# Step schedule of the DLRM kernel re-woven across segments, with the high half of each layer output moved from ScalarE to VectorE

A Trainium2 kernel in raw Bass, reviewed for correctness before it was run.

## The reference

~~~python
import numpy as np
import jax
import jax.numpy as jnp
def _softmax(x, axis=-1):
    return jax.nn.softmax(x, axis=axis)
def _gelu(x):
    return jax.nn.gelu(x, approximate=True)
def _silu(x):
    return jax.nn.silu(x)
def _sigmoid(x):
    return jax.nn.sigmoid(x)
def _layernorm(x, axis=-1, eps=1e-05):
    m = jnp.mean(x, axis=axis, keepdims=True)
    v = jnp.var(x, axis=axis, keepdims=True)
    return (x - m) / jnp.sqrt(v + eps)
def _scatter_add(tgt, idx, src, axis=0):
    return tgt.at[idx].add(src)
def _segment_sum(src, seg, n):
    return jax.ops.segment_sum(src, seg, n)
kernel_name = 'mk_rec_standalone_d1_rec_r8_401c7f'
def setup_inputs(seed: int=0):
    np.random.seed(seed)
    _w = jnp.asarray
    def _rec_inputs():
        import jax
        import jax.numpy as jnp
        _rk = jax.random.key(seed)
        r_numerical_input = -0.00338568 + 1.0005 * jax.random.normal(jax.random.fold_in(_rk, 1), (2048, 13), jnp.float32)
        r_categorical_inputs = jnp.stack([jax.random.randint(jax.random.fold_in(jax.random.fold_in(_rk, 2), 0), (2048,), 2, 12500, jnp.int32), jax.random.randint(jax.random.fold_in(jax.random.fold_in(_rk, 2), 1), (2048,), 1, 99999, jnp.int32), jax.random.randint(jax.random.fold_in(jax.random.fold_in(_rk, 2), 2), (2048,), 0, 12500, jnp.int32), jax.random.randint(jax.random.fold_in(jax.random.fold_in(_rk, 2), 3), (2048,), 5, 12500, jnp.int32), jax.random.randint(jax.random.fold_in(jax.random.fold_in(_rk, 2), 4), (2048,), 20, 99993, jnp.int32), jax.random.randint(jax.random.fold_in(jax.random.fold_in(_rk, 2), 5), (2048,), 0, 99993, jnp.int32), jax.random.randint(jax.random.fold_in(jax.random.fold_in(_rk, 2), 6), (2048,), 2, 99999, jnp.int32), jax.random.randint(jax.random.fold_in(jax.random.fold_in(_rk, 2), 7), (2048,), 2, 99995, jnp.int32), jax.random.randint(jax.random.fold_in(jax.random.fold_in(_rk, 2), 8), (2048,), 0, 99999, jnp.int32), jax.random.randint(jax.random.fold_in(jax.random.fold_in(_rk, 2), 9), (2048,), 2, 99986, jnp.int32), jax.random.randint(jax.random.fold_in(jax.random.fold_in(_rk, 2), 10), (2048,), 4, 99999, jnp.int32), jax.random.randint(jax.random.fold_in(jax.random.fold_in(_rk, 2), 11), (2048,), 15, 99999, jnp.int32), jax.random.randint(jax.random.fold_in(jax.random.fold_in(_rk, 2), 12), (2048,), 0, 99989, jnp.int32), jax.random.randint(jax.random.fold_in(jax.random.fold_in(_rk, 2), 13), (2048,), 5, 99990, jnp.int32), jax.random.randint(jax.random.fold_in(jax.random.fold_in(_rk, 2), 14), (2048,), 2, 99996, jnp.int32), jax.random.randint(jax.random.fold_in(jax.random.fold_in(_rk, 2), 15), (2048,), 3, 99994, jnp.int32), jax.random.randint(jax.random.fold_in(jax.random.fold_in(_rk, 2), 16), (2048,), 0, 99998, jnp.int32), jax.random.randint(jax.random.fold_in(jax.random.fold_in(_rk, 2), 17), (2048,), 13, 99998, jnp.int32), jax.random.randint(jax.random.fold_in(jax.random.fold_in(_rk, 2), 18), (2048,), 10, 12498, jnp.int32), jax.random.randint(jax.random.fold_in(jax.random.fold_in(_rk, 2), 19), (2048,), 0, 99999, jnp.int32), jax.random.randint(jax.random.fold_in(jax.random.fold_in(_rk, 2), 20), (2048,), 0, 99995, jnp.int32), jax.random.randint(jax.random.fold_in(jax.random.fold_in(_rk, 2), 21), (2048,), 1, 99998, jnp.int32), jax.random.randint(jax.random.fold_in(jax.random.fold_in(_rk, 2), 22), (2048,), 1, 99997, jnp.int32), jax.random.randint(jax.random.fold_in(jax.random.fold_in(_rk, 2), 23), (2048,), 2, 99989, jnp.int32), jax.random.randint(jax.random.fold_in(jax.random.fold_in(_rk, 2), 24), (2048,), 6, 12500, jnp.int32), jax.random.randint(jax.random.fold_in(jax.random.fold_in(_rk, 2), 25), (2048,), 2, 99995, jnp.int32)], axis=1)
        return (r_numerical_input, r_categorical_inputs)
    r_numerical_input, r_categorical_inputs = _rec_inputs()
    def _L0_rec_setup():
        import jax, jax.numpy as jnp
        import numpy as np
        B = 2048
        NUM_DENSE = 13
        NUM_TABLES = 26
        VOCAB = 12500
        D = 128
        BOT = [512, 256, 128]
        TOP = [1024, 1024, 512, 256, 1]
        TOP_IN = 27 * 26 // 2 + D + 1
        def _linear_params(key, fan_in, fan_out):
            kw, kb = jax.random.split(key)
            w = jax.random.normal(kw, (fan_out, fan_in), jnp.float32) * np.sqrt(2.0 / (fan_in + fan_out))
            b = jax.random.normal(kb, (fan_out,), jnp.float32) * np.sqrt(1.0 / fan_out)
            return (w, b)
        def _dlrm_forward(numerical_input, categorical_inputs, emb_tables, bot_params, top_params):
            x = numerical_input
            for w, b in bot_params:
                x = jax.nn.relu(x @ w.T + b)
            bottom = x
            emb = jax.vmap(lambda tbl, idx: tbl[idx])(emb_tables, categorical_inputs.T)
            concat = jnp.concatenate([bottom[:, None, :], jnp.transpose(emb, (1, 0, 2))], axis=1)
            inter = jnp.einsum('bnd,bmd->bnm', concat, concat)
            ti, tj = jnp.tril_indices(NUM_TABLES + 1, -1)
            inter_flat = inter[:, ti, tj]
            pad = jnp.zeros((numerical_input.shape[0], 1), dtype=bottom.dtype)
            y = jnp.concatenate([bottom, inter_flat, pad], axis=1)
            for w, b in top_params[:-1]:
                y = jax.nn.relu(y @ w.T + b)
            w, b = top_params[-1]
            return y @ w.T + b
        key = jax.random.key(seed)
        ks = jax.random.split(key, 16)
        numerical_input = jax.random.normal(ks[0], (B, NUM_DENSE), jnp.float32)
        categorical_inputs = jax.random.randint(ks[1], (B, NUM_TABLES), 0, VOCAB, jnp.int64 if jax.config.jax_enable_x64 else jnp.int32)
        bound = np.sqrt(1.0 / VOCAB)
        emb_tables = jax.random.uniform(ks[2], (NUM_TABLES, VOCAB, D), jnp.float32, -bound, bound)
        bw0, bb0 = _linear_params(ks[3], NUM_DENSE, BOT[0])
        bw1, bb1 = _linear_params(ks[4], BOT[0], BOT[1])
        bw2, bb2 = _linear_params(ks[5], BOT[1], BOT[2])
        tw0, tb0 = _linear_params(ks[6], TOP_IN, TOP[0])
        tw0 = tw0.at[:, -1].set(0.0)
        tw1, tb1 = _linear_params(ks[7], TOP[0], TOP[1])
        tw2, tb2 = _linear_params(ks[8], TOP[1], TOP[2])
        tw3, tb3 = _linear_params(ks[9], TOP[2], TOP[3])
        tw4, tb4 = _linear_params(ks[10], TOP[3], TOP[4])
        return dict(numerical_input=numerical_input, categorical_inputs=categorical_inputs, emb_tables=emb_tables, bw0=bw0, bb0=bb0, bw1=bw1, bb1=bb1, bw2=bw2, bb2=bb2, tw0=tw0, tb0=tb0, tw1=tw1, tb1=tb1, tw2=tw2, tb2=tb2, tw3=tw3, tb3=tb3, tw4=tw4, tb4=tb4)
    _L0_rec_all = _L0_rec_setup()
    _L0_rec_in = {k: v for k, v in _L0_rec_all.items() if k in ('emb_tables', 'bw0', 'bb0', 'bw1', 'bb1', 'bw2', 'bb2', 'tw0', 'tb0', 'tw1', 'tb1', 'tw2', 'tb2', 'tw3', 'tb3', 'tw4', 'tb4')}
    del _L0_rec_all
    return {'r_numerical_input': r_numerical_input, 'r_categorical_inputs': r_categorical_inputs, 'L0_rec_emb_tables': _L0_rec_in['emb_tables'], 'L0_rec_bw0': _L0_rec_in['bw0'], 'L0_rec_bb0': _L0_rec_in['bb0'], 'L0_rec_bw1': _L0_rec_in['bw1'], 'L0_rec_bb1': _L0_rec_in['bb1'], 'L0_rec_bw2': _L0_rec_in['bw2'], 'L0_rec_bb2': _L0_rec_in['bb2'], 'L0_rec_tw0': _L0_rec_in['tw0'], 'L0_rec_tb0': _L0_rec_in['tb0'], 'L0_rec_tw1': _L0_rec_in['tw1'], 'L0_rec_tb1': _L0_rec_in['tb1'], 'L0_rec_tw2': _L0_rec_in['tw2'], 'L0_rec_tb2': _L0_rec_in['tb2'], 'L0_rec_tw3': _L0_rec_in['tw3'], 'L0_rec_tb3': _L0_rec_in['tb3'], 'L0_rec_tw4': _L0_rec_in['tw4'], 'L0_rec_tb4': _L0_rec_in['tb4']}
def reference(r_numerical_input, r_categorical_inputs, L0_rec_emb_tables, L0_rec_bw0, L0_rec_bb0, L0_rec_bw1, L0_rec_bb1, L0_rec_bw2, L0_rec_bb2, L0_rec_tw0, L0_rec_tb0, L0_rec_tw1, L0_rec_tb1, L0_rec_tw2, L0_rec_tb2, L0_rec_tw3, L0_rec_tb3, L0_rec_tw4, L0_rec_tb4):
    import jax
    import jax.numpy as jnp
    def _L0_rec_ref(numerical_input, categorical_inputs, emb_tables, bw0, bb0, bw1, bb1, bw2, bb2, tw0, tb0, tw1, tb1, tw2, tb2, tw3, tb3, tw4, tb4):
        import jax, jax.numpy as jnp
        import numpy as np
        B = 2048
        NUM_DENSE = 13
        NUM_TABLES = 26
        VOCAB = 12500
        D = 128
        BOT = [512, 256, 128]
        TOP = [1024, 1024, 512, 256, 1]
        TOP_IN = 27 * 26 // 2 + D + 1
        def _linear_params(key, fan_in, fan_out):
            kw, kb = jax.random.split(key)
            w = jax.random.normal(kw, (fan_out, fan_in), jnp.float32) * np.sqrt(2.0 / (fan_in + fan_out))
            b = jax.random.normal(kb, (fan_out,), jnp.float32) * np.sqrt(1.0 / fan_out)
            return (w, b)
        def _dlrm_forward(numerical_input, categorical_inputs, emb_tables, bot_params, top_params):
            x = numerical_input
            for w, b in bot_params:
                x = jax.nn.relu(x @ w.T + b)
            bottom = x
            emb = jax.vmap(lambda tbl, idx: tbl[idx])(emb_tables, categorical_inputs.T)
            concat = jnp.concatenate([bottom[:, None, :], jnp.transpose(emb, (1, 0, 2))], axis=1)
            inter = jnp.einsum('bnd,bmd->bnm', concat, concat)
            ti, tj = jnp.tril_indices(NUM_TABLES + 1, -1)
            inter_flat = inter[:, ti, tj]
            pad = jnp.zeros((numerical_input.shape[0], 1), dtype=bottom.dtype)
            y = jnp.concatenate([bottom, inter_flat, pad], axis=1)
            for w, b in top_params[:-1]:
                y = jax.nn.relu(y @ w.T + b)
            w, b = top_params[-1]
            return y @ w.T + b
        bot = [(bw0, bb0), (bw1, bb1), (bw2, bb2)]
        top = [(tw0, tb0), (tw1, tb1), (tw2, tb2), (tw3, tb3), (tw4, tb4)]
        return _dlrm_forward(numerical_input, categorical_inputs, emb_tables, bot, top)
    y = _L0_rec_ref(r_numerical_input, r_categorical_inputs, L0_rec_emb_tables, L0_rec_bw0, L0_rec_bb0, L0_rec_bw1, L0_rec_bb1, L0_rec_bw2, L0_rec_bb2, L0_rec_tw0, L0_rec_tb0, L0_rec_tw1, L0_rec_tb1, L0_rec_tw2, L0_rec_tb2, L0_rec_tw3, L0_rec_tb3, L0_rec_tw4, L0_rec_tb4)
    return y
_drawn_inputs = setup_inputs
def setup_inputs(seed=0):
    import zlib
    import numpy as np
    out = dict(_drawn_inputs(seed))
    spreads = {}
    factors = {}
    for name, (base, spread) in spreads.items():
        noise = np.random.default_rng([zlib.crc32(name.encode()), seed]).standard_normal(out[name].shape)
        drawn = base * np.exp(spread * noise) if base else spread * noise
        out[name] = jnp.asarray(drawn.astype(out[name].dtype))
    for name, factor in factors.items():
        out[name] = (out[name] * factor).astype(out[name].dtype)
    return out
~~~

## The kernel before

This version passed the check below.

~~~python
from contextlib import ExitStack
import concourse.bass as bass
from concourse import mybir
ALU = mybir.AluOpType
ACT = mybir.ActivationFunctionType
F32 = mybir.dt.float32
F32R = mybir.dt.float32r
I32 = mybir.dt.int32
P = 128
BATCH = 2048
TILE = 512
TILES = BATCH // TILE
SEG_UNITS = [2, 2, 4, 4, 4]
SEGS = len(SEG_UNITS)
LOOP = (2, 4)
UNITS = BATCH // P
FIRST_UNIT = [sum(SEG_UNITS[:s]) for s in range(SEGS)]
WIDE = [P * n for n in SEG_UNITS]
BASE = [P * n for n in FIRST_UNIT]
TABLES = 26
VOCAB = 12500
D = 128
ITEMS = TABLES + 1
ITEM_PITCH = 32
PAIRS = ITEMS * (ITEMS - 1) // 2
TOP_IN = D + PAIRS + 1
DENSE = 13
S = 4
GRAM_M = (S - 1) * ITEM_PITCH + ITEMS
COLS = ITEMS - 1
CHUNK = 4
CHUNKS = -(-TABLES // CHUNK)
WIDTH = [min(CHUNK, TABLES - CHUNK * k) for k in range(CHUNKS)]
GRAMS = 4
FWDS = -(-COLS // CHUNK)
PAIR_TILES = 3
PAIR_ROWS = [P, P, PAIRS + 1 - 2 * P]
BOT_SIZES = [512, 256, 128]
BOT_BLOCKS = 7
NB = TILES * BOT_BLOCKS
BOT_SPLIT = 6
L0, L1, L2, L3, L4 = 0, 8, 16, 20, 22
BLOCKS = 24
STREAM = 12
RAW_HEAD = 10
RAWC = 1024
def pair_at(n):
    return sum(ITEMS - 1 - i for i in range(n))
def unit_segment(U):
    return max(s for s in range(SEGS) if FIRST_UNIT[s] <= U)
def top_blocks(seg):
    return BLOCKS if WIDE[seg] == TILE else BLOCKS - 1
def front_steps(seg):
    steps, late = [], []
    for U in range(FIRST_UNIT[seg], FIRST_UNIT[seg] + SEG_UNITS[seg]):
        for k in range(CHUNKS):
            steps.append(("chunk", U, k))
            if late and k in (1, 2, 4, 5):
                steps.append(late.pop(0))
        late = [("gram", U, h) for h in range(GRAMS)]
    return steps + late
def fwd_steps(seg, a, b):
    return [("fwd", seg, f) for f in range(a, b)]
def back_steps(seg):
    return [("back", seg, k) for k in range(PAIR_TILES)] + [("x0", seg)]
def weave(blocks, front, lead):
    cost = [1 if b[2] < L1 else 2 for b in blocks]
    whole, done, put = len(front), 0, lead
    steps = front[:lead]
    for b, c in zip(blocks, cost):
        steps.append(b)
        done += c
        upto = lead + round((whole - lead) * done / sum(cost))
        steps += front[put:upto]
        put = upto
    return steps
def head_schedule():
    def first(t, b):
        return [("bottom", t, b)] if t < TILES else []
    bottoms = [("bottom", 0, b) for b in range(4)]
    for t in range(TILES):
        bottoms += [("bottom", t, 4)] + first(t + 1, 0) + first(t + 1, 1)
        bottoms += [("bottom", t, 5)] + first(t + 1, 2) + first(t + 1, 3) + [("bottom", t, 6)]
    at = {("bottom", 0, 3): [("raw", 3), ("pads",)], ("bottom", 0, 4): [("raw", 4)], ("bottom", 0, 6): [("raw", 5)],
          ("bottom", 1, 6): [("raw", 6)], ("bottom", 2, 4): [("raw", 7)], ("bottom", 2, 6): [("raw", 8)],
          ("bottom", 3, 4): [("raw", 9)]}
    front = front_steps(0)
    steps = [("raw", r) for r in range(3)]
    for i, b in enumerate(bottoms):
        steps.append(b)
        steps += at.get(b, [])
        if i >= 10 and i % 2 == 0:
            steps.append(front.pop(0))
    steps += [("split", 0, 0), ("split", 0, 1)] + front
    return steps + fwd_steps(0, 0, FWDS) + back_steps(0)
def segment_schedule(seg):
    blocks = [("block", seg, b) for b in range(top_blocks(seg))]
    nxt = seg + 1 if seg + 1 < SEGS else None
    front = front_steps(nxt) if nxt else []
    steps = weave(blocks[:L3 - 2], front, 3 if nxt else 0)
    if nxt:
        steps += [blocks[18]] + fwd_steps(nxt, 0, 2) + [blocks[19]] + fwd_steps(nxt, 2, 4)
        steps += [blocks[20]] + fwd_steps(nxt, 4, 6) + [blocks[21]] + fwd_steps(nxt, 6, FWDS)
        steps += [blocks[22]] + back_steps(nxt) + blocks[23:]
    else:
        steps += blocks[18:]
    out = []
    for st in steps:
        out.append(st)
        if st[0] == "block" and L1 <= st[2] < L3:
            k = st[2] - L1 + 2
            if k < STREAM:
                out.append(("split", seg, k))
            elif nxt:
                out.append(("split", nxt, k - STREAM))
    return out
SCHEDULE = [head_schedule()] + [segment_schedule(s) for s in range(SEGS)]
def emptied_by(step):
    if step[0] == "chunk":
        return "D" if (CHUNKS * (step[1] % 4) + step[2]) % 3 == 2 else "A"
    if step[0] == "fwd":
        return "A" if step[2] % 3 == 1 else "D"
    return "B"
def number_steps():
    tp_at, tp_a, tp_d, blk_at, split_at = {}, {}, {}, {}, {}
    a = d = 0
    for st in (st for part in SCHEDULE for st in part):
        if st[0] in ("chunk", "fwd", "back"):
            tp_at[st] = len(tp_at) + 1
            a += emptied_by(st) in "AB"
            d += emptied_by(st) in "DB"
            tp_a[tp_at[st]], tp_d[tp_at[st]] = a, d
        elif st[0] in ("bottom", "block"):
            blk_at[st] = len(blk_at) + 1
            if st[2] < (BOT_SPLIT if st[0] == "bottom" else L4):
                split_at[st] = len(split_at) + 1
    return tp_at, tp_a, tp_d, blk_at, split_at
TP_AT, TP_A, TP_D, BLK_AT, SPLIT_AT = number_steps()
_a, _b = ("fwd", LOOP[0] + 1, 0), ("fwd", LOOP[0] + 2, 0)
PER_TP = TP_AT[_b] - TP_AT[_a]
PER_A = TP_A[TP_AT[_b]] - TP_A[TP_AT[_a]]
PER_D = TP_D[TP_AT[_b]] - TP_D[TP_AT[_a]]
PER_UNITS = SEG_UNITS[LOOP[0]]
PER_BLK = BLOCKS
PER_SPLIT = L4
PER_GP = GRAMS * PER_UNITS
assert not any(n % 2 for n in (PER_TP, PER_UNITS, PER_BLK, PER_SPLIT, PER_GP, STREAM))
def raw_number(seg, k):
    return RAW_HEAD + STREAM * seg + k + 1
def dlrm(nc, idx, xt, bw0, bw1, bw2, bias, w4, b4, wt0, wt3, wstream, tables, y):
    with ExitStack() as ctx:
        def sb(name, shape, dt):
            return ctx.enter_context(nc.sbuf_tensor(name, shape, dt))
        def sem(name):
            return ctx.enter_context(nc.semaphore(name))
        W0 = sb("W0", [P, 2, 4, 1024], F32R)
        W3 = sb("W3", [P, 2, RAWC], F32R)
        W4 = sb("W4", [P, 2, 2], F32R)
        Wring = sb("Wring", [P, 2, 2, RAWC], F32R)
        raw = sb("raw", [P, 2, RAWC], F32)
        w4raw = sb("w4raw", [P, 2], F32)
        A = sb("A", [P, 16, TILE], F32R)
        B = sb("B", [P, 16, TILE], F32R)
        staged = sb("staged", [P, 2, TILE], F32)
        bottom_out = sb("bottom_out", [P, BATCH], F32)
        biases = sb("biases", [P, 29], F32)
        bias4 = sb("bias4", [1, 1], F32)
        G = sb("G", [P, TABLES * D], F32)
        E = sb("E", [P, 2, P, ITEM_PITCH], F32)
        X = sb("X", [P, COLS, P], F32)
        Z = sb("Z", [P, S, PAIRS + 1], F32)
        ident = sb("ident", [P, P], F32)
        idx_all = sb("idx_all", [P, UNITS * TABLES], I32)
        idx_unit = sb("idx_unit", [P, 2, TABLES], I32)
        tp = ctx.enter_context(nc.psum_tensor("tp", [P, 2, 512], F32))
        gp = ctx.enter_context(nc.psum_tensor("gp", [P, 2, 2, 512], F32))
        mp = ctx.enter_context(nc.psum_tensor("mp", [P, 2, 512], F32))
        XS = B[:, 8:12, :].rearrange("p a b -> p (a b)")
        BW0 = B[:, 12, :]
        idx_landed = sem("idx_landed")
        small_landed = sem("small_landed")
        raw_landed = [sem(f"raw_landed{i}") for i in range(2)]
        table_offsets = sem("table_offsets")
        consts = sem("consts")
        pads = sem("pads")
        idx_step = sem("idx_step")
        idx_ready = sem("idx_ready")
        idx_copied = sem("idx_copied")
        gather_turn = sem("gather_turn")
        gathered = [sem(f"gathered{k}") for k in range(CHUNKS)]
        w_hi, w_lo, w4_ready = sem("w_hi"), sem("w_lo"), sem("w4_ready")
        w4_hi = sem("w4_hi")
        tp_done, tp_act, tp_dve = sem("tp_done"), sem("tp_act"), sem("tp_dve")
        item0 = sem("item0")
        gp_done, gp_act, gp_dve = sem("gp_done"), sem("gp_act"), sem("gp_dve")
        x0_hi, x0_lo = sem("x0_hi"), sem("x0_lo")
        block_done = sem("block_done")
        block_emptied, h_lo = sem("block_emptied"), sem("h_lo")
        y_stored = sem("y_stored")
        block = ctx.enter_context(nc.Block())
        def run(engine, step):
            for part in SCHEDULE[:LOOP[0] + 1]:
                for kind, *a in part:
                    step(None, kind, *a)
            with engine.Fori(0, LOOP[1] - LOOP[0]) as it:
                for kind, *a in SCHEDULE[LOOP[0] + 1]:
                    step(it, kind, *a)
            for part in SCHEDULE[LOOP[1] + 1:]:
                for kind, *a in part:
                    step(None, kind, *a)
        def at(it, n, per):
            return n if it is None else n + it * per
        @block.sync
        def _(sp):
            sp.dma_start(idx_all[:], idx).then_inc(idx_landed, 16)
            loads = [(raw[0:96, 0, 0:512], bw0), (raw[0:96, 1, :], xt[0]),
                     (raw[:, 0, :], bw1), (raw[:, 1, 0:256], bw2), (raw[0:96, 0, :], xt[1])]
            loads += [(raw[:, (5 + k) % 2, :], wt0[:, k, :]) for k in range(4)]
            loads += [(raw[:, 1, :], wt3)]
            for r, (dst, src) in enumerate(loads):
                if r >= 2:
                    sp.wait_ge(w_lo, r - 1)
                sp.dma_start(dst, src).then_inc(raw_landed[r % 2], 16)
                if r == 1:
                    sp.dma_start(biases[:], bias).then_inc(small_landed, 16)
                    sp.dma_start(w4raw[:], w4).then_inc(small_landed, 16)
                    sp.dma_start(bias4[:], b4).then_inc(small_landed, 16)
            for k in range(2):
                sp.wait_ge(w_lo, raw_number(0, k) - 2)
                sp.dma_start(raw[:, k, :], wstream[k]).then_inc(raw_landed[k], 16)
            def reload(seg, k):
                sp.wait_ge(w_lo, seg * STREAM + raw_number(0, k))
                sp.dma_start(raw[:, k % 2, :], wstream[(k + 2) % STREAM]).then_inc(raw_landed[k % 2], 16)
            with sp.Fori(0, SEGS - 1) as seg:
                for k in range(STREAM):
                    reload(seg, k)
            for k in range(STREAM - 2):
                reload(SEGS - 1, k)
            sp.wait_ge(block_emptied, len(BLK_AT))
            sp.dma_start(y, bottom_out[0:1, :]).then_inc(y_stored, 16)
            sp.wait_ge(y_stored, 16)
        @block.gpsimd
        def _(pool):
            offs = X[:, 0:4, :].rearrange("p a b -> p (a b)").bitcast(I32)[:, 0:UNITS * TABLES]
            pool.iota(offs.rearrange("p (a t) -> p a t", t=TABLES), pattern=[[0, UNITS], [VOCAB, TABLES]],
                      base=0, channel_multiplier=0).then_inc(table_offsets, 1)
            pool.memset(ident[:], 0.0).then_inc(consts, 1)
            pool.wait_ge(consts, 1)
            pool.affine_select(out=ident[:], in_=ident[:], compare_op=ALU.not_equal, fill=1.0, base=0,
                               pattern=[[-1, P]], channel_multiplier=1).then_inc(consts, 1)
            pool.wait_ge(idx_ready, 1)
            def copy_indices(U, par):
                pool.tensor_copy(idx_unit[:, par, :], idx_all[:, bass.ds(U * TABLES, TABLES)]).then_inc(idx_copied, 1)
                pool.wait_ge(idx_copied, U + 1)
                pool.sem_inc(gather_turn, 1)
            def gather_unit(U, it=None):
                for k in range(CHUNKS):
                    if U > 0:
                        pool.wait_ge(tp_done, at(it, TP_AT["chunk", U - 1, k], PER_TP))
                    if k == 0:
                        copy_indices(at(it, U, PER_UNITS), U % 2)
                    else:
                        pool.sem_inc(gather_turn, 1)
                    for i in range(WIDTH[k]):
                        t = CHUNK * k + i
                        pool.indirect_dma_start(G[:, t * D:(t + 1) * D], None, tables,
                                                bass.IndirectOffsetOnAxis(idx_unit[:, U % 2, t:t + 1], 0)
                                                ).then_inc(gathered[k], 16)
            first = FIRST_UNIT[LOOP[0] + 1] + 1
            for U in range(first):
                gather_unit(U)
            with pool.Fori(0, LOOP[1] - LOOP[0] - 1) as it:
                for U in range(first, first + PER_UNITS):
                    gather_unit(U, it)
            for U in range(first + PER_UNITS * (LOOP[1] - LOOP[0] - 1), UNITS):
                gather_unit(U)
        def segment_out(seg, it):
            return bottom_out[:, bass.ds(at(it, BASE[seg], TILE), WIDE[seg])]
        def item0_source(U, it):
            seg = unit_segment(U)
            src = segment_out(seg, it).rearrange("d (s j g) -> d j g s", s=S, j=SEG_UNITS[seg])
            return src[:, U - FIRST_UNIT[seg]]
        def gram_copy(s, U, h):
            rows = ITEM_PITCH if s < S - 1 else ITEMS
            q = 32 * (U - FIRST_UNIT[unit_segment(U)]) + 8 * h
            src = gp[32 * s:32 * s + rows, h % 2, :, 0:4 * S * COLS]
            src = src.rearrange("p b (i c) -> p b i c", c=S * COLS)[:, :, :, s * COLS:(s + 1) * COLS]
            dst = X[32 * s:32 * s + rows, :, q:q + 8]
            return dst.rearrange("p n (b i) -> p b i n", b=2), src
        def tp_bank(st):
            return (TP_AT[st] - 1) % 2
        def chunk_copy(U, k):
            dst = E[:, U % 2, :, 1 + CHUNK * k:1 + CHUNK * k + WIDTH[k]].rearrange("d p i -> d i p")
            src = tp[:, tp_bank(("chunk", U, k)), 0:WIDTH[k] * P]
            return dst, src.rearrange("d (i p) -> d i p", i=WIDTH[k])
        def fwd_copies(seg, f):
            rows = WIDE[seg] // S
            for n in range(CHUNK * f, min(CHUNK * f + CHUNK, COLS)):
                i = n - CHUNK * f
                src = tp[0:rows, tp_bank(("fwd", seg, f)), i * P:(i + 1) * P].rearrange("q (s m) -> q s m", s=S)
                yield Z[0:rows, :, pair_at(n):pair_at(n) + COLS - n], src[:, :, n + 1:ITEMS]
        def out_tiles(b):
            if b < L1:
                return A[:, b], A[:, 8 + b], 7 + b
            if b < L2:
                return B[:, b - L1], B[:, 8 + b - L1], 7 + b
            if b < L3:
                return A[:, b - L2], A[:, 4 + b - L2], 7 + b
            return B[:, 8 + b - L3], B[:, 10 + b - L3], 7 + b
        def bottom_tiles(t, b):
            if b < 4:
                return A[:, 8 * (t % 2) + b], A[:, 8 * (t % 2) + 4 + b], b
            return B[:, 4 * (t % 2) + b - 4], B[:, 4 * (t % 2) + b - 2], b
        def raw_parts(r):
            if r == 0:
                return raw[0:96, 0, 0:512], BW0[0:96], BW0, (32, 64)
            if r in (1, 4):
                half = XS[:, RAWC * (r // 4):RAWC * (r // 4 + 1)]
                return raw[0:96, r % 2, :], half[0:96], half, (64, 96)
            if r == 2:
                return raw[:, 0, :], Wring[:, 0, 0, :], Wring[:, 0, 1, :], (0, P)
            if r == 3:
                return raw[:, 1, 0:256], Wring[:, 1, 0, 0:256], Wring[:, 1, 1, 0:256], (0, P)
            if r < 9:
                return raw[:, r % 2, :], W0[:, 0, r - 5], W0[:, 1, r - 5], (0, P)
            return raw[:, 1, :], W3[:, 0], W3[:, 1], (0, P)
        def slot_used(seg, k):
            if seg == 0 and k < 2:
                return NB
            return BLK_AT["block", seg, L1 + k - 2] if k >= 2 else BLK_AT["block", seg - 1, L3 + k - 2]
        @block.scalar
        def _(act):
            def empty_split(it, st, hi, col, w):
                n, ns = BLK_AT[st], SPLIT_AT[st]
                act.wait_ge(block_done, at(it, n, PER_BLK))
                src, b = mp[:, (n - 1) % 2, 0:w], biases[:, col:col + 1]
                act.activation(hi[:, 0:w], src, ACT.Relu, bias=b)
                if ns > 2:
                    act.wait_ge(h_lo, at(it, ns - 2, PER_SPLIT))
                act.activation(staged[:, (ns - 1) % 2, 0:w], src, ACT.Relu, bias=b).then_inc(block_emptied, 1)
            def step(it, kind, *a):
                st = (kind, *a)
                if kind == "raw":
                    r, = a
                    act.wait_ge(raw_landed[r % 2], 16 * (r // 2 + 1))
                    src, hi, _, _ = raw_parts(r)
                    act.activation(hi, src, ACT.Copy).then_inc(w_hi, 1)
                    if r == 3:
                        act.activation(W4[:, 0], w4raw[:], ACT.Copy).then_inc(w4_hi, 1)
                elif kind == "split":
                    seg, k = a
                    act.wait_ge(raw_landed[k % 2], at(it, 16 * ((raw_number(seg, k) - 1) // 2 + 1), 16 * STREAM // 2))
                    act.wait_ge(block_done, at(it, slot_used(seg, k), PER_BLK))
                    act.activation(Wring[:, k % 2, 0], raw[:, k % 2], ACT.Copy).then_inc(w_hi, 1)
                elif kind == "bottom":
                    t, b = a
                    if b < BOT_SPLIT:
                        hi, _, col = bottom_tiles(t, b)
                        empty_split(None, st, hi, col, TILE)
                    else:
                        act.wait_ge(block_done, BLK_AT[st])
                        act.activation(bottom_out[:, t * TILE:(t + 1) * TILE], mp[:, (BLK_AT[st] - 1) % 2, :], ACT.Relu,
                                       bias=biases[:, 6:7]).then_inc(block_emptied, 1)
                elif kind == "block":
                    seg, b = a
                    if b < L4:
                        hi, _, col = out_tiles(b)
                        empty_split(it, st, hi, col, WIDE[seg])
                    else:
                        act.wait_ge(block_done, at(it, BLK_AT[st], PER_BLK))
                        act.activation(bottom_out[0:1, bass.ds(at(it, BASE[seg] + (b - L4) * 256, TILE), 256)],
                                       mp[0:1, (BLK_AT[st] - 1) % 2, 0:256], ACT.Identity, bias=bias4[:]
                                       ).then_inc(block_emptied, 1)
                elif kind == "chunk":
                    U, k = a
                    if k == 0:
                        act.wait_ge(tp_done, at(it, TP_AT[st], PER_TP))
                        tile = BASE[unit_segment(U)] // TILE
                        act.wait_ge(block_emptied, BLK_AT["bottom", tile if it is None else TILES - 1, 6])
                        act.activation(E[:, U % 2, :, 0].rearrange("d (g s) -> d g s", s=S),
                                       item0_source(U, it), ACT.Copy).then_inc(item0, 1)
                    if emptied_by(st) == "A":
                        act.wait_ge(tp_done, at(it, TP_AT[st], PER_TP))
                        dst, src = chunk_copy(U, k)
                        act.activation(dst, src, ACT.Copy).then_inc(tp_act, 1)
                elif kind == "gram":
                    U, h = a
                    act.wait_ge(gp_done, at(it, GRAMS * U + h + 1, PER_GP))
                    for s in range(2):
                        dst, src = gram_copy(s, U, h)
                        last = act.activation(dst, src, ACT.Copy)
                    last.then_inc(gp_act, 1)
                elif kind == "fwd" and emptied_by(st) == "A":
                    act.wait_ge(tp_done, at(it, TP_AT[st], PER_TP))
                    for dst, src in fwd_copies(*a):
                        last = act.activation(dst, src, ACT.Copy)
                    last.then_inc(tp_act, 1)
                elif kind == "back":
                    seg, k = a
                    act.wait_ge(tp_done, at(it, TP_AT[st], PER_TP))
                    act.activation(B[0:PAIR_ROWS[k], 1 + k, 0:WIDE[seg]], tp[0:PAIR_ROWS[k], tp_bank(st), 0:WIDE[seg]],
                                   ACT.Copy).then_inc(tp_act, 1)
                elif kind == "x0":
                    seg, = a
                    act.activation(B[:, 0, 0:WIDE[seg]], segment_out(seg, it), ACT.Copy).then_inc(x0_hi, 1)
            act.wait_ge(small_landed, 48)
            run(act, step)
        @block.vector
        def _(dve):
            def minus_hi(dst, full, hi):
                return dve.tensor_tensor(dst, full, hi.bitcast(F32), ALU.subtract)
            def take_lo(it, st, hi, lo, w):
                dve.wait_ge(block_emptied, at(it, BLK_AT[st], PER_BLK))
                minus_hi(lo[:, 0:w], staged[:, (SPLIT_AT[st] - 1) % 2, 0:w], hi[:, 0:w]).then_inc(h_lo, 1)
            def step(it, kind, *a):
                st = (kind, *a)
                if kind == "raw":
                    r, = a
                    dve.wait_ge(w_hi, r + 1)
                    src, hi, lo, (p0, p1) = raw_parts(r)
                    minus_hi(lo[p0:p1], src[p0:p1], hi[p0:p1]).then_inc(w_lo, 1)
                    if r == 3:
                        dve.wait_ge(w4_hi, 1)
                        minus_hi(W4[:, 1], w4raw[:], W4[:, 0]).then_inc(w4_ready, 1)
                elif kind == "pads":
                    dve.wait_ge(idx_ready, 1)
                    dve.memset(X[96:128], 0.0).then_inc(pads, 1)
                    dve.memset(E[:, :, :, ITEMS:ITEM_PITCH], 0.0).then_inc(pads, 1)
                    dve.memset(Z[:, :, PAIRS:PAIRS + 1], 0.0).then_inc(pads, 1)
                elif kind == "split":
                    seg, k = a
                    dve.wait_ge(w_hi, at(it, raw_number(seg, k), STREAM))
                    minus_hi(Wring[:, k % 2, 1], raw[:, k % 2], Wring[:, k % 2, 0]).then_inc(w_lo, 1)
                elif kind == "bottom":
                    t, b = a
                    if b < BOT_SPLIT:
                        hi, lo, _ = bottom_tiles(t, b)
                        take_lo(None, st, hi, lo, TILE)
                elif kind == "block":
                    seg, b = a
                    if b < L4:
                        hi, lo, _ = out_tiles(b)
                        take_lo(it, st, hi, lo, WIDE[seg])
                elif kind == "chunk":
                    if emptied_by(st) == "D":
                        dve.wait_ge(tp_done, at(it, TP_AT[st], PER_TP))
                        dst, src = chunk_copy(*a)
                        dve.tensor_copy(dst, src).then_inc(tp_dve, 1)
                elif kind == "gram":
                    U, h = a
                    if U == 0 and h == 0:
                        dve.wait_ge(pads, 1)
                    dve.wait_ge(gp_done, at(it, GRAMS * U + h + 1, PER_GP))
                    for s in range(2, S):
                        dst, src = gram_copy(s, U, h)
                        last = dve.tensor_copy(dst, src)
                    last.then_inc(gp_dve, 1)
                elif kind == "fwd" and emptied_by(st) == "D":
                    dve.wait_ge(tp_done, at(it, TP_AT[st], PER_TP))
                    for dst, src in fwd_copies(*a):
                        last = dve.tensor_copy(dst, src)
                    last.then_inc(tp_dve, 1)
                elif kind == "back":
                    seg, k = a
                    dve.wait_ge(tp_act, at(it, TP_A[TP_AT[st]], PER_A))
                    minus_hi(B[0:PAIR_ROWS[k], 5 + k, 0:WIDE[seg]], tp[0:PAIR_ROWS[k], tp_bank(st), 0:WIDE[seg]],
                             B[0:PAIR_ROWS[k], 1 + k, 0:WIDE[seg]]).then_inc(tp_dve, 1)
                elif kind == "x0":
                    seg, = a
                    dve.wait_ge(x0_hi, at(it, seg + 1, 1))
                    minus_hi(B[:, 4, 0:WIDE[seg]], segment_out(seg, it), B[:, 0, 0:WIDE[seg]]).then_inc(x0_lo, 1)
            n_idx = UNITS * TABLES
            scratch = X[:].rearrange("p a b -> p (a b)")
            offs = scratch[:, 0:n_idx].bitcast(I32)
            wrap, clamped = scratch[:, 512:512 + n_idx], scratch[:, 1024:1024 + n_idx]
            dve.wait_ge(idx_landed, 16)
            dve.tensor_scalar(wrap, idx_all[:], 0.0, float(VOCAB), ALU.is_lt, ALU.mult).then_inc(idx_step, 1)
            dve.wait_ge(idx_step, 1)
            dve.tensor_tensor(clamped, wrap, idx_all[:], ALU.add).then_inc(idx_step, 1)
            dve.wait_ge(idx_step, 2)
            dve.tensor_scalar(clamped, clamped, 0.0, float(VOCAB - 1), ALU.max, ALU.min).then_inc(idx_step, 1)
            dve.wait_ge(idx_step, 3)
            dve.wait_ge(table_offsets, 1)
            dve.tensor_tensor(idx_all[:], clamped, offs, ALU.add).then_inc(idx_ready, 1)
            dve.wait_ge(small_landed, 48)
            run(dve, step)
        @block.tensor
        def _(pe):
            def products(st, k_tiles, width=TILE):
                out = mp[:, (BLK_AT[st] - 1) % 2, 0:width]
                last_k = len(k_tiles) - 1
                for k, (whi, wlo, xhi, xlo, wait) in enumerate(k_tiles):
                    if wait:
                        pe.wait_ge(*wait)
                    o = out[0:whi.shape[1]]
                    pe.matmul(o, whi, xhi, start=(k == 0), stop=False)
                    pe.matmul(o, whi, xlo, start=False, stop=False)
                    last = pe.matmul(o, wlo, xhi, start=False, stop=(k == last_k))
                last.then_inc(block_done, 1)
            def wait_for_bank(it, st):
                last = TP_AT[st] - 2
                if last < 1:
                    return
                who = next(emptied_by(x) for x, n in TP_AT.items() if n == last)
                if who == "A":
                    pe.wait_ge(tp_act, at(it, TP_A[last], PER_A))
                else:
                    pe.wait_ge(tp_dve, at(it, TP_D[last], PER_D))
            def step(it, kind, *a):
                st = (kind, *a)
                if kind in ("bottom", "block") and BLK_AT[st] > 2:
                    pe.wait_ge(block_emptied, at(it, BLK_AT[st] - 2, PER_BLK))
                if kind == "bottom":
                    t, b = a
                    if b < 4:
                        pe.wait_ge(w_lo, 2 if t < 2 else 5)
                        pe.matmul(mp[:, (BLK_AT[st] - 1) % 2, :], BW0[0:96, b * P:(b + 1) * P],
                                  XS[0:96, t * TILE:(t + 1) * TILE], start=True, stop=True).then_inc(block_done, 1)
                    elif b < 6:
                        m = b - 4
                        pe.wait_ge(w_lo, 3)
                        products(st, [(Wring[:, 0, 0, k * 256 + m * P:k * 256 + (m + 1) * P],
                                       Wring[:, 0, 1, k * 256 + m * P:k * 256 + (m + 1) * P],
                                       *bottom_tiles(t, k)[:2], (h_lo, SPLIT_AT["bottom", t, k])) for k in range(4)])
                    else:
                        pe.wait_ge(w_lo, 4)
                        products(st, [(Wring[:, 1, 0, k * P:(k + 1) * P], Wring[:, 1, 1, k * P:(k + 1) * P],
                                       *bottom_tiles(t, 4 + k)[:2], (h_lo, SPLIT_AT["bottom", t, 4 + k]))
                                      for k in range(2)])
                elif kind == "block":
                    seg, b = a
                    w = WIDE[seg]
                    def ready(first, k):
                        return (h_lo, at(it, SPLIT_AT["block", seg, first + k], PER_SPLIT))
                    if b < L1:
                        if b == 0:
                            pe.wait_ge(w_lo, RAW_HEAD)
                            pe.wait_ge(x0_lo, at(it, seg + 1, 1))
                            pe.wait_ge(tp_dve, at(it, TP_D[TP_AT["back", seg, PAIR_TILES - 1]], PER_D))
                        rows = [P] + PAIR_ROWS
                        products(st, [(W0[0:rows[k], 0, k, b * P:(b + 1) * P], W0[0:rows[k], 1, k, b * P:(b + 1) * P],
                                       B[0:rows[k], k, 0:w], B[0:rows[k], 4 + k, 0:w], None) for k in range(4)], w)
                    elif b < L3:
                        q = b - L1
                        pe.wait_ge(w_lo, at(it, raw_number(seg, q), STREAM))
                        src, first = (A, L0) if b < L2 else (B, L1)
                        start = b in (L1, L2)
                        products(st, [(Wring[:, q % 2, 0, k * P:(k + 1) * P], Wring[:, q % 2, 1, k * P:(k + 1) * P],
                                       src[:, k, 0:w], src[:, 8 + k, 0:w], ready(first, k) if start else None)
                                      for k in range(8)], w)
                    elif b < L4:
                        m = b - L3
                        products(st, [(W3[:, 0, k * 256 + m * P:k * 256 + (m + 1) * P],
                                       W3[:, 1, k * 256 + m * P:k * 256 + (m + 1) * P],
                                       A[:, k, 0:w], A[:, 4 + k, 0:w], ready(L2, k) if m == 0 else None)
                                      for k in range(4)], w)
                    else:
                        if seg == 0:
                            pe.wait_ge(w4_ready, 1)
                        c = slice((b - L4) * 256, (b - L4 + 1) * 256)
                        products(st, [(W4[:, 0, k:k + 1], W4[:, 1, k:k + 1], B[:, 8 + k, c], B[:, 10 + k, c],
                                       ready(L3, k) if b == L4 else None) for k in range(2)], 256)
                elif kind == "chunk":
                    U, k = a
                    pe.wait_ge(gathered[k], at(it, 16 * WIDTH[k] * (U + 1), 16 * WIDTH[k] * PER_UNITS))
                    wait_for_bank(it, st)
                    for i in range(WIDTH[k]):
                        t = CHUNK * k + i
                        last = pe.transpose(tp[:, tp_bank(st), i * P:(i + 1) * P], G[:, t * D:(t + 1) * D], ident[:])
                    last.then_inc(tp_done, 1)
                elif kind == "gram":
                    U, h = a
                    if U == 0 and h == 0:
                        pe.wait_ge(pads, 3)
                    if h == 0:
                        n = TP_AT["chunk", U, CHUNKS - 1]
                        pe.wait_ge(tp_act, at(it, TP_A[n], PER_A))
                        pe.wait_ge(tp_dve, at(it, TP_D[n], PER_D))
                        pe.wait_ge(item0, at(it, U + 1, PER_UNITS))
                    if GRAMS * U + h >= 2:
                        pe.wait_ge(gp_act, at(it, GRAMS * U + h - 1, PER_GP))
                        pe.wait_ge(gp_dve, at(it, GRAMS * U + h - 1, PER_GP))
                    for i in range(8):
                        p = S * (8 * h + i)
                        four = E[:, U % 2, p:p + S, :]
                        last = pe.matmul(gp[0:GRAM_M, h % 2, i // 4, (i % 4) * S * COLS:(i % 4 + 1) * S * COLS],
                                         four.rearrange("d s m -> d (s m)")[:, 0:GRAM_M], four[:, :, 0:COLS],
                                         start=True, stop=True)
                    last.then_inc(gp_done, 1)
                elif kind == "fwd":
                    seg, f = a
                    if f == 0:
                        n = GRAMS * (FIRST_UNIT[seg] + SEG_UNITS[seg])
                        pe.wait_ge(gp_act, at(it, n, PER_GP))
                        pe.wait_ge(gp_dve, at(it, n, PER_GP))
                    wait_for_bank(it, st)
                    rows = WIDE[seg] // S
                    for n in range(CHUNK * f, min(CHUNK * f + CHUNK, COLS)):
                        i = n - CHUNK * f
                        last = pe.transpose(tp[0:rows, tp_bank(st), i * P:(i + 1) * P], X[:, n, 0:rows], ident[:])
                    last.then_inc(tp_done, 1)
                elif kind == "back":
                    seg, k = a
                    if k == 0:
                        n = TP_AT["fwd", seg, FWDS - 1]
                        pe.wait_ge(tp_act, at(it, TP_A[n], PER_A))
                        pe.wait_ge(tp_dve, at(it, TP_D[n], PER_D))
                    wait_for_bank(it, st)
                    rows = WIDE[seg] // S
                    for s in range(S):
                        last = pe.transpose(tp[0:PAIR_ROWS[k], tp_bank(st), s * rows:(s + 1) * rows],
                                            Z[0:rows, s, k * P:k * P + PAIR_ROWS[k]], ident[0:rows, 0:rows])
                    last.then_inc(tp_done, 1)
            pe.wait_ge(consts, 2)
            run(pe, step)
def kernel(**inputs):
    import numpy as np
    import concourse.bacc as bacc
    from concourse import mybir as mb
    from concourse.bass_utils import run_bass_kernel_spmd
    v = {k.replace("L0_rec_", ""): np.asarray(a) for k, a in inputs.items()}
    idx = [v["r_categorical_inputs"][b:b + w].reshape(S, n, P // S, TABLES).transpose(2, 0, 1, 3).reshape(P, -1)
           for b, w, n in zip(BASE, WIDE, SEG_UNITS)]
    xt3 = np.zeros((96, BATCH), np.float32)
    bw03 = np.zeros((96, BOT_SIZES[0]), np.float32)
    for q in range(3):
        xt3[32 * q:32 * q + DENSE] = v["r_numerical_input"].T
        bw03[32 * q:32 * q + DENSE] = v["bw0"].T
    def k_major(w):
        out, k = w.shape
        return w.T.reshape(k // P, P, out).transpose(1, 0, 2)
    def m_blocks(w):
        out, k = w.shape
        return w.reshape(out // P, P, k // P, P).transpose(0, 3, 2, 1).reshape(out // P, P, k)
    order = [D + m * (m - 1) // 2 + n for n in range(COLS) for m in range(n + 1, ITEMS)]
    cols = list(range(D)) + order + [TOP_IN - 1]
    w0 = np.zeros((1024, 4 * P), np.float32)
    w0[:, :TOP_IN] = v["tw0"][:, cols]
    bias = np.concatenate([v[n].reshape(-1, P) for n in ("bb0", "bb1", "bb2", "tb0", "tb1", "tb2", "tb3")]).T
    arrays = {
        "idx": np.concatenate(idx, axis=1),
        "xt": np.stack([xt3[:, :RAWC], xt3[:, RAWC:]]),
        "bw0": bw03,
        "bw1": k_major(v["bw1"]).reshape(P, -1),
        "bw2": k_major(v["bw2"]).reshape(P, -1),
        "bias": bias,
        "w4": v["tw4"].reshape(2, P).T,
        "b4": v["tb4"].reshape(1, 1),
        "wt0": k_major(w0),
        "wt3": k_major(v["tw3"]).reshape(P, -1),
        "wstream": np.concatenate([m_blocks(v["tw1"]), m_blocks(v["tw2"])]),
        "tables": v["emb_tables"].reshape(TABLES * VOCAB, D),
    }
    arrays = {k: np.ascontiguousarray(a) for k, a in arrays.items()}
    nc = bacc.Bacc("TRN2", target_bir_lowering=False, num_devices=1)
    t = {k: nc.dram_tensor(k, a.shape, mb.dt.from_np(a.dtype), kind="ExternalInput").ap() for k, a in arrays.items()}
    y = nc.dram_tensor("y", (1, BATCH), mb.dt.from_np(np.dtype("float32")), kind="ExternalOutput").ap()
    dlrm(nc, t["idx"], t["xt"], t["bw0"], t["bw1"], t["bw2"], t["bias"], t["w4"], t["b4"], t["wt0"], t["wt3"],
         t["wstream"], t["tables"], y)
    r = run_bass_kernel_spmd(nc, [arrays], core_ids=[0])
    return r.results[0]["y"].reshape(BATCH, 1)
~~~

## The change

ScalarE now makes one pass over each layer's PSUM output, into `staged`, and VectorE derives both the rounded float32r high half and the residual from it. The schedule is rearranged so that TensorE waits less: the last unit's grams are spread around blocks 16 and 17, and the back transposes start as soon as their own columns of `Z` exist. Each weight split is held until just before the next block. Segment 0 also transposes the first unit of segment 2 ahead of time, which shortens the front of segment 1.

~~~diff
--- before.py
+++ after.py
@@ -49,21 +49,26 @@
 def unit_segment(U):
     return max(s for s in range(SEGS) if FIRST_UNIT[s] <= U)
 def top_blocks(seg):
     return BLOCKS if WIDE[seg] == TILE else BLOCKS - 1
-def front_steps(seg):
+def front_steps(seg, skip=0):
     steps, late = [], []
-    for U in range(FIRST_UNIT[seg], FIRST_UNIT[seg] + SEG_UNITS[seg]):
-        for k in range(CHUNKS):
-            steps.append(("chunk", U, k))
-            if late and k in (1, 2, 4, 5):
-                steps.append(late.pop(0))
-        late = [("gram", U, h) for h in range(GRAMS)]
-    return steps + late
+    for i, U in enumerate(range(FIRST_UNIT[seg], FIRST_UNIT[seg] + SEG_UNITS[seg])):
+        if i >= skip:
+            for k in range(CHUNKS):
+                steps.append(("chunk", U, k))
+                if late and k in (1, 2, 4, 5):
+                    steps.append(late.pop(0))
+        late = gram_steps(U)
+    return steps
+def gram_steps(U):
+    return [("gram", U, h) for h in range(GRAMS)]
+def last_unit(seg):
+    return FIRST_UNIT[seg] + SEG_UNITS[seg] - 1
 def fwd_steps(seg, a, b):
     return [("fwd", seg, f) for f in range(a, b)]
-def back_steps(seg):
-    return [("back", seg, k) for k in range(PAIR_TILES)] + [("x0", seg)]
+def back_steps(seg, a, b):
+    return [("back", seg, k) for k in range(a, b)]
 def weave(blocks, front, lead):
     cost = [1 if b[2] < L1 else 2 for b in blocks]
     whole, done, put = len(front), 0, lead
     steps = front[:lead]
@@ -83,38 +88,45 @@
         bottoms += [("bottom", t, 5)] + first(t + 1, 2) + first(t + 1, 3) + [("bottom", t, 6)]
     at = {("bottom", 0, 3): [("raw", 3), ("pads",)], ("bottom", 0, 4): [("raw", 4)], ("bottom", 0, 6): [("raw", 5)],
           ("bottom", 1, 6): [("raw", 6)], ("bottom", 2, 4): [("raw", 7)], ("bottom", 2, 6): [("raw", 8)],
           ("bottom", 3, 4): [("raw", 9)]}
-    front = front_steps(0)
+    front = front_steps(0) + gram_steps(last_unit(0))
     steps = [("raw", r) for r in range(3)]
     for i, b in enumerate(bottoms):
         steps.append(b)
         steps += at.get(b, [])
-        if i >= 10 and i % 2 == 0:
+        if i >= HEAD_START and i % 2 == 0:
             steps.append(front.pop(0))
     steps += [("split", 0, 0), ("split", 0, 1)] + front
-    return steps + fwd_steps(0, 0, FWDS) + back_steps(0)
+    return steps + fwd_steps(0, 0, FWDS) + back_steps(0, 0, PAIR_TILES) + [("x0", 0)]
+HEAD_START = 10
 def segment_schedule(seg):
-    blocks = [("block", seg, b) for b in range(top_blocks(seg))]
-    nxt = seg + 1 if seg + 1 < SEGS else None
-    front = front_steps(nxt) if nxt else []
-    steps = weave(blocks[:L3 - 2], front, 3 if nxt else 0)
-    if nxt:
-        steps += [blocks[18]] + fwd_steps(nxt, 0, 2) + [blocks[19]] + fwd_steps(nxt, 2, 4)
-        steps += [blocks[20]] + fwd_steps(nxt, 4, 6) + [blocks[21]] + fwd_steps(nxt, 6, FWDS)
-        steps += [blocks[22]] + back_steps(nxt) + blocks[23:]
-    else:
-        steps += blocks[18:]
-    out = []
+    b = [("block", seg, b) for b in range(top_blocks(seg))]
+    n = seg + 1
+    if n == SEGS:
+        return with_splits(b, seg, None)
+    ahead = [("chunk", FIRST_UNIT[n + 1], k) for k in range(CHUNKS)] if seg == 0 else []
+    grams = gram_steps(last_unit(n))
+    steps = weave(b[:16], front_steps(n, skip=int(seg == 1)), 3)
+    steps += grams[:1] + [b[16]] + ahead[:2] + grams[1:3] + [b[17]] + ahead[2:3] + grams[3:]
+    steps += [b[18]] + fwd_steps(n, 0, 2) + [b[19]] + fwd_steps(n, 2, 4) + [b[20]] + fwd_steps(n, 4, 5)
+    steps += back_steps(n, 0, 1) + fwd_steps(n, 5, 6) + [b[21]] + ahead[3:5] + fwd_steps(n, 6, 7) + back_steps(n, 1, 2)
+    steps += [b[22]] + back_steps(n, 2, 3) + [("x0", n)] + b[23:] + ahead[5:]
+    return with_splits(steps, seg, n)
+def with_splits(steps, seg, nxt):
+    out, due = [], []
     for st in steps:
+        if st[0] == "block":
+            out += due
+            due = []
         out.append(st)
         if st[0] == "block" and L1 <= st[2] < L3:
             k = st[2] - L1 + 2
             if k < STREAM:
-                out.append(("split", seg, k))
+                due = [("split", seg, k)]
             elif nxt:
-                out.append(("split", nxt, k - STREAM))
-    return out
+                due = [("split", nxt, k - STREAM)]
+    return out + due
 SCHEDULE = [head_schedule()] + [segment_schedule(s) for s in range(SEGS)]
 def emptied_by(step):
     if step[0] == "chunk":
         return "D" if (CHUNKS * (step[1] % 4) + step[2]) % 3 == 2 else "A"
@@ -194,9 +206,9 @@
         item0 = sem("item0")
         gp_done, gp_act, gp_dve = sem("gp_done"), sem("gp_act"), sem("gp_dve")
         x0_hi, x0_lo = sem("x0_hi"), sem("x0_lo")
         block_done = sem("block_done")
-        block_emptied, h_lo = sem("block_emptied"), sem("h_lo")
+        block_emptied, h_hi, h_lo = sem("block_emptied"), sem("h_hi"), sem("h_lo")
         y_stored = sem("y_stored")
         block = ctx.enter_context(nc.Block())
         def run(engine, step):
             for part in SCHEDULE[:LOOP[0] + 1]:
@@ -329,16 +341,15 @@
                 return NB
             return BLK_AT["block", seg, L1 + k - 2] if k >= 2 else BLK_AT["block", seg - 1, L3 + k - 2]
         @block.scalar
         def _(act):
-            def empty_split(it, st, hi, col, w):
+            def empty_split(it, st, col, w):
                 n, ns = BLK_AT[st], SPLIT_AT[st]
-                act.wait_ge(block_done, at(it, n, PER_BLK))
-                src, b = mp[:, (n - 1) % 2, 0:w], biases[:, col:col + 1]
-                act.activation(hi[:, 0:w], src, ACT.Relu, bias=b)
                 if ns > 2:
                     act.wait_ge(h_lo, at(it, ns - 2, PER_SPLIT))
-                act.activation(staged[:, (ns - 1) % 2, 0:w], src, ACT.Relu, bias=b).then_inc(block_emptied, 1)
+                act.wait_ge(block_done, at(it, n, PER_BLK))
+                act.activation(staged[:, (ns - 1) % 2, 0:w], mp[:, (n - 1) % 2, 0:w], ACT.Relu,
+                               bias=biases[:, col:col + 1]).then_inc(block_emptied, 1)
             def step(it, kind, *a):
                 st = (kind, *a)
                 if kind == "raw":
                     r, = a
@@ -354,19 +365,17 @@
                     act.activation(Wring[:, k % 2, 0], raw[:, k % 2], ACT.Copy).then_inc(w_hi, 1)
                 elif kind == "bottom":
                     t, b = a
                     if b < BOT_SPLIT:
-                        hi, _, col = bottom_tiles(t, b)
-                        empty_split(None, st, hi, col, TILE)
+                        empty_split(None, st, bottom_tiles(t, b)[2], TILE)
                     else:
                         act.wait_ge(block_done, BLK_AT[st])
                         act.activation(bottom_out[:, t * TILE:(t + 1) * TILE], mp[:, (BLK_AT[st] - 1) % 2, :], ACT.Relu,
                                        bias=biases[:, 6:7]).then_inc(block_emptied, 1)
                 elif kind == "block":
                     seg, b = a
                     if b < L4:
-                        hi, _, col = out_tiles(b)
-                        empty_split(it, st, hi, col, WIDE[seg])
+                        empty_split(it, st, out_tiles(b)[2], WIDE[seg])
                     else:
                         act.wait_ge(block_done, at(it, BLK_AT[st], PER_BLK))
                         act.activation(bottom_out[0:1, bass.ds(at(it, BASE[seg] + (b - L4) * 256, TILE), 256)],
                                        mp[0:1, (BLK_AT[st] - 1) % 2, 0:256], ACT.Identity, bias=bias4[:]
@@ -408,11 +417,15 @@
         @block.vector
         def _(dve):
             def minus_hi(dst, full, hi):
                 return dve.tensor_tensor(dst, full, hi.bitcast(F32), ALU.subtract)
-            def take_lo(it, st, hi, lo, w):
+            def split_output(it, st, hi, lo, w):
+                n = SPLIT_AT[st]
+                whole = staged[:, (n - 1) % 2, 0:w]
                 dve.wait_ge(block_emptied, at(it, BLK_AT[st], PER_BLK))
-                minus_hi(lo[:, 0:w], staged[:, (SPLIT_AT[st] - 1) % 2, 0:w], hi[:, 0:w]).then_inc(h_lo, 1)
+                dve.tensor_copy(hi[:, 0:w], whole).then_inc(h_hi, 1)
+                dve.wait_ge(h_hi, at(it, n, PER_SPLIT))
+                minus_hi(lo[:, 0:w], whole, hi[:, 0:w]).then_inc(h_lo, 1)
             def step(it, kind, *a):
                 st = (kind, *a)
                 if kind == "raw":
                     r, = a
@@ -434,14 +447,14 @@
                 elif kind == "bottom":
                     t, b = a
                     if b < BOT_SPLIT:
                         hi, lo, _ = bottom_tiles(t, b)
-                        take_lo(None, st, hi, lo, TILE)
+                        split_output(None, st, hi, lo, TILE)
                 elif kind == "block":
                     seg, b = a
                     if b < L4:
                         hi, lo, _ = out_tiles(b)
-                        take_lo(it, st, hi, lo, WIDE[seg])
+                        split_output(it, st, hi, lo, WIDE[seg])
                 elif kind == "chunk":
                     if emptied_by(st) == "D":
                         dve.wait_ge(tp_done, at(it, TP_AT[st], PER_TP))
                         dst, src = chunk_copy(*a)
@@ -600,12 +613,12 @@
                         last = pe.transpose(tp[0:rows, tp_bank(st), i * P:(i + 1) * P], X[:, n, 0:rows], ident[:])
                     last.then_inc(tp_done, 1)
                 elif kind == "back":
                     seg, k = a
-                    if k == 0:
-                        n = TP_AT["fwd", seg, FWDS - 1]
-                        pe.wait_ge(tp_act, at(it, TP_A[n], PER_A))
-                        pe.wait_ge(tp_dve, at(it, TP_D[n], PER_D))
+                    col = max(n for n in range(COLS) if pair_at(n) < P * (k + 1))
+                    n = TP_AT["fwd", seg, col // CHUNK]
+                    pe.wait_ge(tp_act, at(it, TP_A[n], PER_A))
+                    pe.wait_ge(tp_dve, at(it, TP_D[n], PER_D))
                     wait_for_bank(it, st)
                     rows = WIDE[seg] // S
                     for s in range(S):
                         last = pe.transpose(tp[0:PAIR_ROWS[k], tp_bank(st), s * rows:(s + 1) * rows],
~~~

## The check

The check is the build for the chip, then a run in the instruction-level simulator with its race detector on. The run must end, and the outputs must be finite and agree with the reference within bounds. The ways it can end:

A. it passes
B. a data race: two accesses to the same memory (SBUF, PSUM or DRAM) that nothing orders, a PSUM bank conflict among them
C. a semaphore race: a wait that different increments can meet, or an increment or clear that is not ordered with a wait and can change what the wait sees
D. deadlock or hang: instructions wait on each other for ever, whether the build finds the cycle, the simulator stops, or the run times out
E. NaN or inf turns up in an output or on the way
F. wrong values: finite, but they differ from the reference by more than the check allows
G. a read of memory that was never written or still holds another tile's data, or an access out of bounds
H. the build refuses the kernel: no space, an operand or instruction that the hardware rules do not allow, or a check of the builder such as low-precision accumulation
I. the chip stops the program with an error

## The review, before the run

**High half on VectorE.**
- `split_output` waits `block_emptied`, copies `staged` to `hi` with `then_inc(h_hi, 1)`, waits `h_hi` at `SPLIT_AT`, then subtracts. The Trainium skill's VectorE page says a same-engine read after write needs a semaphore, and this wait supplies it.
- `h_hi` rises once per split step, in schedule order. The loop adds `PER_SPLIT` = 22, which is the number of blocks below `L4`.
- TensorE still waits only on `h_lo`. The subtract follows the `h_hi` wait, so `h_lo` covers both halves.
- Overwriting an old `hi` tile is ordered by `block_done`, then ScalarE, then `block_emptied`, then VectorE. This is the path `lo` already used.
- `B[0..3]` now alternates between a VectorE writer (layer 1 high) and a ScalarE writer (`back`, `x0`). TensorE sits between them through `h_lo` and `tp_done`.

**`staged` ring.** ScalarE waits `h_lo >= ns - 2` before it writes. That covers both VectorE reads of the slot, because the subtract comes after the copy. Swapping the order of the two ScalarE waits adds no cycle, since both concern earlier or same-step work.

**Numerics.** The copy is float32 to float32r, so it should round as the ScalarE write did. VectorE already wrote float32r `lo` tiles.

**Early back transposes.**
- `pair_at(5)` = 120, `pair_at(6)` = 141, `pair_at(12)` = 246, `pair_at(13)` = 260.
- back 0 (columns 0–127) therefore needs fwd 1, back 1 (128–255) needs fwd 3, and back 2 needs fwd 6. `col // CHUNK` gives 1, 3 and 6.
- Later copies may still be in flight. fwd 2 starts at column 180 and fwd 4 at 296, so they miss back 0 and back 1 respectively.
- The copies interleave over `s`, but ScalarE and VectorE already wrote such interleaved slices of `Z` unordered in the passing version.
- `B[0..7]` is last read by block 19. The first back step follows block 20 on TensorE, and the copies wait `tp_done`.

**Unit 4 run ahead.**
- Its chunks write `E[:, 0]`, last read by the grams of unit 2, which all lie inside the weave. The grams of unit 3 read `E[:, 1]`.
- `item0` for unit 4 needs bottom tile 1, finished in the head. Row 0 of that range is overwritten by the result only in segment 2.
- No gram of unit 4 runs before segment 1, so `X` is not touched before `fwd` of segment 1 has read it.
- `front_steps(2, skip=1)` sets `late` to the grams of unit 4 and pops them among the chunks of unit 5, so gram numbering stays sequential.
- The gather of unit U still waits `TP_AT["chunk", U - 1, k]`, and chunk order by unit is kept.

**Loop counts.**
- Segments 2 and 3 have the same step pattern, with no `ahead` and `skip` 0.
- One period has 28 chunks, 7 fwd and 3 back, so `PER_TP` = 38, which is even. `PER_A` = 19 + 2 + 3 = 24 and `PER_D` = 9 + 5 + 3 = 17.
- The last two transposition steps before either trip are back 1 and back 2. `wait_for_bank` therefore picks the same emptier on both trips.
- `PER_BLK` is 24, so `mp` bank parity holds.

**Deferred splits.** Split k is placed before block `L1 + k - 1` and is used by block `L1 + k`. Splits for the next segment's slots 0 and 1 land before blocks 19 and 20, after their `slot_used` blocks 18 and 19. Order and counts for `w_hi`, `w_lo` and `raw_landed` are unchanged, and `due` is empty at each loop boundary.

**Deadlock.** All three compute engines walk one list, and every wait points to an earlier step, or within a step from TensorE to ScalarE to VectorE. The head order is unchanged: chunk (0, 0) still follows bottom (0, 6).

**PSUM and build.** `tp`, `gp` and `mp` keep 2 + 4 + 2 banks. Each `tp` write waits for the step two before it, and `back` still makes VectorE wait for ScalarE. `HEAD_START` is defined before `SCHEDULE` is evaluated.

The place that deserves the least trust is the finer `Z` dependency of `back`, followed by the float32r rounding of the VectorE copy. The column numbers close the first, and the existing float32r writes support the second.

A 90%, B 3%, C 1%, D 2%, E 0.5%, F 2%, G 0.5%, H 0.7%, I 0.3%.

Forecast: A

## The result

The version passed the check.

## Why

Two runs are shown: the version before passed and this version passed. The reasons below come from reading the code. No run leaves out a single line, so every slip named here is "not run".

**Two dependent VectorE instructions.** The subtraction reads the tile that the copy has just written. `dve.tensor_copy(hi[:, 0:w], whole).then_inc(h_hi, 1)` and `dve.wait_ge(h_hi, at(it, n, PER_SPLIT))` order them. `h_hi` rises once per split step: 24 times in the head, then 22 per segment, which equals `PER_SPLIT = L4`. Without the wait, the pair would be a read after write on one engine with no semaphore.

**`staged`.** ScalarE fills a slot again after `act.wait_ge(h_lo, at(it, ns - 2, PER_SPLIT))`. The subtraction is the later of the two reads of a slot and carries the `h_lo` increment, so one count covers both reads. Putting that increment on the copy would have freed the slot too early.

**High tiles with a new writer.** TensorE's `h_lo` waits cover both halves. In `B`, `back` and `x0` still write high halves from ScalarE, while VectorE now writes the layer outputs. The path runs from VectorE through `h_lo` to blocks 16–19, then through the `back` transposes and `tp_done` to ScalarE. `back` 0 stands after `b[20]`, and blocks 16–19 are the last readers of the old `B[0..7]`. Placed before `b[19]`, it would have let new data overwrite tiles that block 19 still needed.

**Partial `Z` waits.** `col = max(n for n in range(COLS) if pair_at(n) < P * (k + 1))` gives columns 5, 12 and 25, hence fwd 1, 3 and 6. `back` 0 reads columns 0–127, and fwd 2 starts at 180. `back` 1 reads 128–255, and fwd 4 starts at 296. `TP_A` and `TP_D` are running counts, so each wait also covers the earlier fwd steps. Choosing fwd 2 for `back` 1 would have left column group 12, which covers 246–259, out of this wait. In this schedule `wait_for_bank` covers it anyway: each transposition step waits until the step two before it is emptied, so fwd 3 is emptied before `back` 1 starts, and the fwd steps that `back` 0 and `back` 2 need are covered in the same way.

**`tp` banks.** In the schedules of segments 1 to 3 the new order is fwd 4, back 0, fwd 5, fwd 6, back 1, back 2; segment 0 has two chunks of unit 4 between fwd 5 and fwd 6. `wait_for_bank` looks up the step two earlier in `TP_AT`, so it follows the order by itself. Each loop trip holds 28 chunks, 7 fwd and 3 back steps, 38 in all. That is even, so bank parity holds, and both trips are preceded by back 1 and back 2.

**Unit 4 ahead of time.** Only its chunks move into segment 0. They reuse `E[:, 0]` after the grams of unit 2, which the weave has already issued. The grams of unit 4 stay in segment 1, after segment 1's fwd steps have read `X`. `skip=int(seg == 1)` drops the chunks but still sets `late = gram_steps(U)`, so no gram is lost.

**Progress.** The compute engines walk one list, and their waits on each other point backwards in it or from TensorE to ScalarE to VectorE within a step. `HEAD_START = 10` keeps the earlier order: bottom (0, 6) is entry 10 of `bottoms`, and chunk (0, 0) follows it. A value of 8 would put chunk (0, 0) first. ScalarE would then wait for `block_emptied` 11, which it raises itself only later in its own stream.

**Numerics.** The low half is computed from the stored high half, so the split does not depend on ScalarE and VectorE rounding identically. It needs the stored value to be what TensorE uses, and to lie close enough to the whole value that the low-times-low product, which `products` leaves out, stays small.

The evidence does not settle whether the new schedule is faster, how much error margin remains, or how VectorE rounds a copy to float32r.

## On a chip

The pass does not show that a chip rounds the VectorE copy into float32r as the simulator does; nothing shown states that rule. The Trainium skill's page on VectorE reports measured cases in which the second of two dependent VectorE instructions without a semaphore read stale data on silicon, so the `h_hi` wait is needed there as well. Whether TensorE idles less on a chip was not run.

## The review in hindsight

The forecast was right. The new dependency of `back` was worked out with numbers: `pair_at` values of 120, 141, 246 and 260 gave fwd 1, 3 and 6, and the starts at 180 and 296 showed that later copies miss the columns being read. The review did not note that `wait_for_bank` already orders those fwd steps before `back` in this schedule. The loop counts of 38, 24 and 17 closed the semaphore side.

One argument was weaker than it could have been. "The copy is float32 to float32r, so it should round as the ScalarE write did" rests on analogy. The line `minus_hi(lo[:, 0:w], whole, hi[:, 0:w])` gives a better reason, because the residual is taken from the stored high half and so equal rounding on the two engines is not needed.

The deadlock paragraph speaks only of the three compute engines. The gather wait is treated elsewhere in the review. The weight reload loop is covered only by the remark that the order and counts of `w_lo` and `raw_landed` are unchanged, which is true.

## What to carry to other kernels

When work moves from one engine to another, list every reader of the buffer between them and check that the releasing increment sits on the last of those reads and that the other reads are ordered before it. Give two dependent VectorE instructions a semaphore; the skill's VectorE page measured stale reads without one. When a wait for everything is narrowed to a wait for one part, compute the exact columns read and the columns that each unfinished writer touches. When steps are reordered around a rolled loop, recount the increments per trip, the bank parity and the steps just before each trip.
